# A change to a kernel

A Trainium2 kernel in raw Bass. Each change is traced through the code before it is run; then its result is given, and at the end why.

## The inputs

The reference program's inputs, by name, type and shape:

~~~text
x: float32 [1, 4096, 512]
ctx_1024: float32 [1, 3202, 512]
itok_BxS2_4_31999: int32 [1, 3202]
ctxb_2048x64: float32 [1, 3202, 64]
L0_xattn_A: float32 [64, 64]
L0_xattn_Bmat: float32 [512, 64]
L0_xattn_Cmat: float32 [64, 512]
L0_xattn_W_in: float32 [512, 512]
L0_xattn_b_in: float32 [512]
L0_xattn_W_qkv: float32 [1536, 512]
L0_xattn_b_qkv: float32 [1536]
L0_xattn_W_o: float32 [512, 512]
L0_xattn_b_o: float32 [512]
L0_xattn_W_prog: float32 [512, 64]
L0_xattn_b_prog: float32 [512]
L0_xattn_g1: float32 [512]
L0_xattn_beta1: float32 [512]
L0_xattn_g2: float32 [512]
L0_xattn_beta2: float32 [512]
~~~

## The kernel

This version passes the check below. Parts that the changes do not touch are left out, as marked.

~~~python
from contextlib import ExitStack
import concourse.bass as bass
from concourse import mybir
F32 = mybir.dt.float32
F32R = mybir.dt.float32r
I32 = mybir.dt.int32
ALU = mybir.AluOpType
ACT = mybir.ActivationFunctionType
AX_X = mybir.AxisListType.X
P = 128
T = 4096
KEYS = 3202
NT = -(-KEYS // P)
KPAD = NT * P
H = 512
FC = H // P
NH = 8
HD = H // NH
SD = 64
EPS = 1e-5
SCALE = HD ** -0.5
GT = 2
GW = GT * P
X_G = T // GW
C_G = KPAD // GW
NG = X_G + C_G
X_SLOTS = 8
OG_SLOTS = 3
LN_SLOTS = 4
QB = 512
QT = QB // P
PAIRS = NH // 2
# ... lines 33 to 53 stand in the diff
    return u > 0 and t % 2 == 1
def tiles_added(u):
    return NJ * max(u - 1, 0)
# ... lines 57 to 63 left out
def ctx_maxima(g):
    if g < 2:
        return []
    if g == C_G - 1:
        return [(0, m) for m in range(21, NM)]
    third = [(1, g - 3)] if 3 <= g < C_G - 2 else [(0, 20)] if g == C_G - 2 else []
# ... lines 70 to 76 stand in the diff
def projected(n):
    return 4 * (n + 1) if n < X_G else 4 * X_G + 6 * (n + 1 - X_G)
def x_slot(n):
# ... lines 80 to 84 left out
def unit(w):
    return w % BLOCKS, PAIR_ORDER[w // BLOCKS]
# ... lines 87 to 96 left out
def b_sum(u, t):
    return 16 * (len(B_TILES) * u + B_TILES.index(t) + 1)
def build(nc, x, ctx, ctxb, w_qkv_t, w_o_t, w_in, bmat, w_prog_t, a_t, cmat, cols, bo_rows, b_prog, out):
    es = ExitStack()
    with es:
        base = -(-nc.sbuf_base // 32) * 32
        es.enter_context(nc.sbuf_tensor("arena", [P, 53200], F32))
        def at(name, shape, offset, dt=F32):
            return nc.alloc_sbuf_tensor_at(name, shape, dt, offset=base + 4 * offset)
        def sem(name):
# ... lines 107 to 112 stand in the diff
        VV = PAIRS * 2 * KPAD
        RR = VV + NT * H
        kk = at("kk", [P, PAIRS, 2, KPAD], 0, F32R)
        v = at("v", [P, NT, H], VV)
        w3 = at("w3", [P, 3, FC, H], VV)
        win_sb = at("win_sb", [P, FC, H], VV + 12 * H)
        b_sb = at("b_sb", [P, FC, SD], VV + 16 * H)
        x_slots = [at("xs0", [P, GT, H], RR + 10240)] \
            + [at(f"xs{i}", [P, GT, H], VV + (18 + 2 * i) * H) for i in (1, 2, 3)] \
            + [at(f"xs{i}", [P, GT, H], (i + 2) * KPAD - 1280) for i in (4, 5)] \
# ... lines 123 to 127 left out
        def wq(lo):
            return kk[:, 0, lo, 0:FC * H].rearrange("p (c n) -> p c n", c=FC)
# ... lines 130 to 133 left out
        qh = [at("qh0", [P, QB], RR + 11264, F32R)] + [at(f"qh{i}", [P, QB], RR + QB * (i - 1), F32R) for i in (1, 2)]
        ql = [at(f"ql{i}", [P, QB], RR + 1024 + QB * i, F32R) for i in (0, 1)]
        sh = [at(f"sh{i}", [P, QB], RR + 2048 + QB * i, F32R) for i in (0, 1)]
        pt = [at(f"pt{i}", [P, 2 * QB], RR + 3072 + 2 * QB * i) for i in range(4)] \
# ... lines 138 to 145 stand in the diff
        acca = [at("acca0", [P, 2 * QB], RR + 9216), at("acca1", [P, 2 * QB], 3072)]
        ost = at("ost", [P, 2, QB], RR + 10240, F32R)
        mx_row = at("mx_row", [P, 2, QT], RR + 11776)
        mx_part = [at("mx_part0", [P, QT, 2, 7], RR + 12032), at("mx_part1", [P, QT, 2, 7], RR + 11784)]
        shift_row = at("shift_row", [2 * QT, P], RR + 11840, F32R)
        qx = at("qx", [P, QB], RR + 12096, F32R)
        oraw = at("oraw", [P, QB], RR + 12096)
        lnb = at("lnb", [P, 64], RR + 11968)
# ... lines 154 to 162 left out
        ones = at("ones", [P, HD], RR + 12864)
        w_u = at("w_u", [P, FC, SD], RR + 12928)
        col = at("col", [P, 8, FC], RR + 13184)
        small = at("small", [P, 48], RR + 13216)
        stats = small[:, 0:12].rearrange("p (t s) -> p t s", t=GT)
        mv = small[:, 12:16].rearrange("p (t s) -> p t s", t=GT)
        ve = small[:, 16:18]
        yi = small[:, 18:20].bitcast(I32)
        ya = at("ya", [P, LN_SLOTS, GT], RR + 11776)
# ... lines 172 to 178 stand in the diff
        og = at("og", [P, OG_SLOTS, 2, FC, GW], 6656, F32R)
        xb = at("xb", [P, 2, GT, H], 16896)
        bo = at("bo", [P, H], 18944)
        bvb = at("bvb", [P, FC, P], 19456)
        x1_first = at("x1_first", [P, 10 * GT, H], 19968)
        x1_last = at("x1_last", [P, 6 * GT, H], 0)
# ... lines 185 to 219 left out
        ps = es.enter_context(nc.psum_tensor("ps", [P, 8, 512], F32))
        cols_loaded = sem("cols_loaded"); w_loaded = [sem("wq_loaded"), sem("wk_loaded"), sem("wv_loaded")]
        win_loaded = sem("win_loaded")
        consts = sem("consts"); ones_set = sem("ones_set")
        bias_mm = sem("bias_mm"); bias_ready = sem("bias_ready")
        wu_mm = sem("wu_mm"); wu_raw = sem("wu_raw"); cu_mm = sem("cu_mm"); wu_ready = sem("wu_ready")
        wq_hi = sem("wq_hi"); wq_lo = sem("wq_lo"); w_scaled = sem("w_scaled"); wkv_hi = sem("wkv_hi"); wkv_lo = sem("wkv_lo")
        xs_loaded = [sem(f"xs_loaded_{i}") for i in range(X_SLOTS)]
        ln_step = sem("ln_step"); ln_ready = sem("ln_ready"); normed = sem("normed"); turned = sem("turned")
        n_hi = sem("n_hi"); n_ready = sem("n_ready"); proj_done = sem("proj_done")
        q_hi = sem("q_hi"); q_ready = sem("q_ready"); q_stored = [sem("q_stored_0"), sem("q_stored_1")]
        k_stored = sem("k_stored"); k_loaded = sem("k_loaded")
# ... lines 232 to 238 stand in the diff
        den_taken = sem("den_taken"); den8_loaded = sem("den8_loaded"); rden_ready = sem("rden_ready")
        rden_stored = sem("rden_stored"); rdenb_loaded = sem("rdenb_loaded"); o_taken = sem("o_taken"); o_scaled = sem("o_scaled")
        o_hi = sem("o_hi"); o_lo = sem("o_lo"); o_stored = sem("o_stored")
        wo_loaded = sem("wo_loaded"); bo_loaded = sem("bo_loaded"); wo_hi = sem("wo_hi"); wo_lo = sem("wo_lo")
        bvb_ready = sem("bvb_ready"); bo_mm = sem("bo_mm"); bo_ready = sem("bo_ready")
        og_loaded = [sem(f"og_loaded_{i}") for i in range(OG_SLOTS)]; x2_loaded = [sem("x2_loaded_0"), sem("x2_loaded_1")]
        xb_ready = sem("xb_ready"); y_done = sem("y_done"); x1_ready = sem("x1_ready")
        ln2_ready = sem("ln2_ready"); normed2 = sem("normed2"); n2_turned = sem("n2_turned"); n2t_ready = sem("n2t_ready")
        u_done = sem("u_done"); u_ready = sem("u_ready")
        mod_loaded = sem("mod_loaded"); cb_summed = sem("cb_summed"); mean_mm = sem("mean_mm"); mean_ready = sem("mean_ready")
        mod_mm = sem("mod_mm"); mod_ready = sem("mod_ready")
        c_cleared = sem("c_cleared"); c_hi = sem("c_hi"); c_ready = sem("c_ready")
        z_done = sem("z_done"); silu_done = sem("silu_done"); st_ready = sem("st_ready")
        u_low_ready = sem("u_low_ready"); v_cleared = sem("v_cleared"); v_started = sem("v_started"); seq_set = sem("seq_set"); seq_hi = sem("seq_hi"); seq_lo = sem("seq_lo"); cmp_step = sem("cmp_step"); sums_done = sem("sums_done"); flag_ready = sem("flag_ready"); tick = sem("tick")
        seq_z = sem("seq_z"); seq_silu = sem("seq_silu"); seq_st = sem("seq_st")
        s_hi = sem("s_hi"); s_lo = sem("s_lo"); f_done = sem("f_done"); f_added = sem("f_added"); stored = sem("stored")
# ... lines 255 to 260 left out
        def _(sp):
            def load_xs(n):
                wait(sp, turned, 2 * (x_before(n) + 1))
                src = x.rearrange("(g t p) f -> g p t f", p=P, t=GT)[n] if n < X_G \
                    else ctx.rearrange("(g t p) f -> g p t f", p=P, t=GT)[n - X_G]
                sp.dma_start(xs(n)[:, :, :], src).then_inc(xs_loaded[x_slot(n)], 16)
# ... lines 267 to 278 left out
            def store_k(g):
                for p in (0, 1):
                    sp.wait_ge(k_ready, FC * g + PAIR_ORDER.index(p) + 1)
                    keys = slice(g * GW, (g + 1) * GW)
                    sp.dma_start(k_scratch[p][:, :, keys], kk[:, p, :, keys].bitcast(F32)).then_inc(k_stored, 16)
            def send_shift(w):
                sp.wait_ge(shift_ready, w + 1)
                wait(sp, sh_loaded, 16 * (w - 1))
                wait(sp, shb_loaded, 16 * (w - 2))
                sp.dma_start(m_scratch[w % 2].rearrange("h (q k) -> (h q) k", k=P), shift_row[:, :].bitcast(F32)).then_inc(sh_stored, 16)
                sp.wait_ge(sh_stored, 16 * (w + 1))
                sp.dma_start(sh[w % 2][0:HD + 1:HD, :].bitcast(F32), m_scratch[w % 2]).then_inc(sh_loaded, 16)
            def spread_shift(w):
                wait(sp, shifted, tiles_added(w - 1))
                sp.dma_start(shb[w % 2][:, :, :], m_scratch[w % 2:w % 2 + 1].to_broadcast([P, 2, QB])).then_inc(shb_loaded, 16)
# ... lines 294 to 303 stand in the diff
                for h in (0, 1):
                    sp.dma_start(rdenb[HD * h:HD * (h + 1), :], r_scratch[u % 2, h:h + 1].to_broadcast([HD, QB]))\
                        .then_inc(rdenb_loaded, 16)
            def load_k(pi, part):
                sp.wait_ge(k_stored, 32 * C_G)
# ... lines 309 to 324 left out
            for n in range(X_SLOTS, NG):
# ... lines 326 to 328 left out
                if n == X_SLOTS + X_G + 1:
# ... lines 330 to 333 left out
                    sp.dma_start(qx[:, :].bitcast(F32), q_scratch[b, 0, p]).then_inc(qx_loaded, 16)
                if n - X_SLOTS - 1 >= X_G:
                    store_k(n - X_SLOTS - 1 - X_G)
            for g in range(NG - X_SLOTS - 1 - X_G, C_G - 1):
                store_k(g)
            sp.wait_ge(proj_done, projected(NG - 1) - 2)
            load_ql(0)
            for w in (1, 2):
                load_qh(w)
# ... lines 343 to 348 stand in the diff
                sp.dma_start(o_scratch[b].rearrange("l c p k -> c p l k")[p], ost[:, :, :].bitcast(F32)).then_inc(o_stored, 16)
            def load_og(d):
                for lo in (0, 1):
                    src = o_scratch[d // 2, lo].rearrange("c p k -> p c k")[:, :, (d % 2) * GW:(d % 2 + 1) * GW]
                    sp.dma_start(og[:, d % OG_SLOTS, lo].bitcast(F32), src).then_inc(og_loaded[d % OG_SLOTS], 16)
# ... lines 354 to 356 left out
            sp.wait_ge(k_stored, 32 * C_G)
            for u in range(UNITS):
                wait(sp, scored, NT * u)
# ... lines 360 to 371 left out
                if u == UNITS - 1:
                    sp.wait_ge(o_stored, 16 * (UNITS - BLOCKS + 1))
                    sp.wait_ge(shifted, tiles_added(UNITS - 1))
# ... lines 375 to 380 stand in the diff
                    send_shift(u + 1)
                    spread_shift(u + 1)
                if u > 0:
                    store_o(u - 1)
                if u == UNITS - 1:
                    sp.wait_ge(bo_mm, 1)
# ... lines 387 to 392 stand in the diff
                        sp.wait_ge(o_stored, 16 * (UNITS - BLOCKS + d // 2 + 1))
                    load_og(d)
# ... lines 395 to 415 left out
        def _(pool):
            nc.gpsimd.memset(ident[:, :], 0.0).then_inc(consts, 1)
            pool.wait_ge(consts, 1)
# ... lines 419 to 428 stand in the diff
            for w in (1, 2):
                pool.wait_ge(bias_mm, w + 1)
# ... lines 431 to 441 left out
            def add_tile(u, t):
                n, acc = NT * u + t, accp[u % 2]
                pool.wait_ge(exped, n + 1)
                if t == 0:
                    wait(pool, added_a[u % 2], 16 * (len(A_TILES) + 1) * (u // 2))
                    nc.gpsimd.tensor_copy(acc[:, :], pt[n % PT_SLOTS][:, :]).then_inc(added_p, 1)
                else:
                    pool.wait_ge(added_p, p_sum(u, t) - 1)
                    nc.gpsimd.tensor_tensor(acc[:, :], acc[:, :], pt[n % PT_SLOTS][:, :], ALU.add).then_inc(added_p, 1)
            def send_a(u, t):
                n, acc = NT * u + t, acca[u % 2]
                pool.wait_ge(exped, n + 1)
                if t == A_TILES[0]:
                    wait(pool, sum_spread, u - 1)
                    nc.gpsimd.dma_start(acc[:, :], pt[n % PT_SLOTS][:, :]).then_inc(added_a[u % 2], 16)
                else:
                    pool.wait_ge(added_a[u % 2], a_sum(u, t) - 16)
                    nc.gpsimd.dma_start(acc[:, :], pt[n % PT_SLOTS][:, :], accum_op=ALU.add).then_inc(added_a[u % 2], 16)
            def send_b(u, t):
                n = NT * u + t
                pool.wait_ge(exped, n + 1)
                if t == B_TILES[0]:
                    wait(pool, added_p, P_SUMS * u)
                    nc.gpsimd.dma_start(accb[:, :], pt[n % PT_SLOTS][:, :]).then_inc(added_b, 16)
                else:
                    pool.wait_ge(added_b, b_sum(u, t) - 16)
                    nc.gpsimd.dma_start(accb[:, :], pt[n % PT_SLOTS][:, :], accum_op=ALU.add).then_inc(added_b, 16)
            def add_b(u):
                acc = accp[u % 2]
                pool.wait_ge(added_b, 16 * len(B_TILES) * (u + 1))
                pool.wait_ge(added_p, P_SUMS * (u + 1) - 1)
                nc.gpsimd.tensor_tensor(acc[:, :], acc[:, :], accb[:, :], ALU.add).then_inc(added_p, 1)
            def send_sum(u):
# ... lines 475 to 483 stand in the diff
                nc.gpsimd.tensor_tensor(ost[:, 1], oraw[:, :], ost[:, 0].bitcast(F32), ALU.subtract).then_inc(o_lo, 1)
            def add_bias(d):
                pool.wait_ge(x2_loaded[d % 2], 16 * (d // 2 + 1))
                for t in range(GT):
                    ins = nc.gpsimd.tensor_tensor(xb[:, d % 2, t], xb[:, d % 2, t], bo[:, :], ALU.add)
                ins.then_inc(xb_ready, 1)
            for u in range(UNITS):
                for t in range(NT):
                    if t in A_TILES:
# ... lines 493 to 500 stand in the diff
                        low_o(u - 1)
                    if t == 23 and u == UNITS - 1:
                        pool.wait_ge(bo_ready, 1)
                        for d in (0, 1):
                            add_bias(d)
                add_b(u)
# ... lines 507 to 512 stand in the diff
                    low_o(UNITS - 1)
            for d in range(X_G):
# ... lines 515 to 518 left out
        def _(act):
            def norm(n):
                act.wait_ge(ln_ready, n + 1)
                for t in range(GT):
                    ins = nc.scalar.activation(xs(n)[:, t], xs(n)[:, t], ACT.Identity,
                                               bias=nmr1[:, n // 2 % 2, n % 2 * GT + t:n % 2 * GT + t + 1],
                                               scale=ya1[:, n // 2 % 2, n % 2 * GT + t:n % 2 * GT + t + 1])
# ... lines 526 to 533 left out
            def high_q(n, chunks):
                wait(act, q_stored[n % 2], 32 * (n // 2))
                if n == 0:
                    act.wait_ge(bias_ready, 1)
                for c in chunks:
                    act.wait_ge(proj_done, projected(n - 1) + (c + 1))
                    nc.scalar.activation(q_stage(n % 2, 0)[:, c], ps[:, 2 + c, 0:GW], ACT.Identity,
                                         bias=bqkv[:, 0, c:c + 1]).then_inc(q_hi, 1)
            def take_v(g, t):
                act.wait_ge(proj_done, projected(X_G + g - 1) + ((1, 4)[t] if g < C_G - 1 else (5, 6)[t]))
                nc.scalar.activation(v[:, GT * g + t], ps[:, 7, :], ACT.Copy).then_inc(v_ready, 1)
            def high_k(g, i):
                c = PAIR_ORDER[i]
                act.wait_ge(proj_done, projected(X_G + g - 1) + ((2, 3, 5, 6)[i] if g < C_G - 1 else i + 1))
                nc.scalar.activation(kk[:, c, 0, g * GW:(g + 1) * GW], ps[:, 2 + i % 3, 0:GW], ACT.Identity,
                                     bias=bqkv[:, 1, c:c + 1]).then_inc(k_hi, 1)
            def shift(w):
                act.wait_ge(max_turned, w + 1)
                wait(act, sh_stored, 16 * w)
                nc.scalar.activation(shift_row[:, :], ps[0:2 * QT, turn_bank(w), 0:P], ACT.Copy, scale=-1.0)\
                    .then_inc(shift_ready, 1)
            act.wait_ge(cols_loaded, 16)
            act.wait_ge(w_loaded[0], 16)
            for c in range(FC):
                nc.scalar.activation(wq(0)[:, c], w3[:, 0, c], ACT.Identity, scale=g1[:, c:c + 1]).then_inc(wq_hi, 1)
# ... lines 559 to 561 left out
            for n in range(NG):
# ... lines 563 to 568 left out
                if n < X_G:
                    high_q(n, range(2 if n == 0 else 0, FC))
                    if 5 <= n < 13:
                        w, c = divmod(n - 5, FC)
                        act.wait_ge(w_scaled, n - 4)
                        nc.scalar.activation(wkv[:, w, 0, c], w3[:, w + 1, c], ACT.Copy).then_inc(wkv_hi, 1)
# ... lines 575 to 588 left out
            for i in range(FC):
                high_k(C_G - 1, i)
            shift(0)
            for t in range(GT):
                take_v(C_G - 1, t)
            def exp_tile(u, t):
                n = NT * u + t
                if added(u, t):
                    act.wait_ge(shifted, tiles_added(u) + t // 2 + 1)
# ... lines 598 to 606 stand in the diff
                    else:
                        act.wait_ge(added_p, p_sum(v_, t_))
                elif n >= 4:
                    act.wait_ge(k_stored, 32 * C_G)
# ... lines 611 to 627 stand in the diff
                wait(act, o_stored, 16 * u)
                nc.scalar.activation(ost[:, 0], oraw[:, :], ACT.Copy).then_inc(o_hi, 1)
            for u in range(UNITS):
                for j in range(NJ):
                    exp_tile(u, 2 * j)
                    exp_tile(u, 2 * j + 1)
# ... lines 634 to 639 stand in the diff
                    if j == TURN_STEP and u + 1 < UNITS:
                        shift(u + 1)
                    if u == UNITS - 2 and j in (3, 5, 7, 9):
                        c = (j - 3) // 2
                        act.wait_ge(wo_loaded, 16)
                        nc.scalar.activation(wo_hl[:, 0, c], wo_raw[:, c], ACT.Copy).then_inc(wo_hi, 1)
            take_o(UNITS - 1)
            def norm2(d):
                act.wait_ge(ln2_ready, d + 1)
                wait(act, n2_turned, 2 * (d - 1))
                for t in range(GT):
                    ins = nc.scalar.activation(xn[:, d % 2, t], x1(d)[:, t], ACT.Identity,
                                               bias=nmr[:, d % LN_SLOTS, t:t + 1], scale=ya[:, d % LN_SLOTS, t:t + 1])
                ins.then_inc(normed2, 1)
            def take_n2(d):
                wait(act, u_done, d // 2)
# ... lines 656 to 659 left out
            def take_u(i):
# ... lines 661 to 667 left out
                for a in (0, 1):
                    d = 2 * i + a
                    ins = nc.scalar.activation(u_high[SD:2 * SD, d * GW:(d + 1) * GW], ps[SD * a:SD * (a + 1), 6, 0:GW],
                                               ACT.Identity, bias=cu[a])
                ins.then_inc(u_ready, 1)
            norm2(0)
            for d in range(X_G):
                if d + 1 < X_G:
                    norm2(d + 1)
                if d > 0 and d % 2 == 0:
                    take_u(d // 2 - 1)
# ... lines 679 to 684 stand in the diff
                    act.wait_ge(v_cleared, 1)
                    nc.scalar.activation(v_steps[:, SCAN_FROM, :], v_steps[:, 0, :], ACT.Silu).then_inc(v_started, 1)
                if d == 13:
                    act.wait_ge(mod_ready, 1)
                    act.wait_ge(c_cleared, 1)
                    for rows in (slice(0, SD), slice(SD, 2 * SD)):
                        nc.scalar.activation(c1[rows, :], c_aug[0:SD, :], ACT.Copy)
                    nc.scalar.activation(c2[SD:SD + 1, :], c_aug[SD:SD + 1, :], ACT.Copy).then_inc(c_hi, 1)
# ... lines 693 to 704 left out
            def high_s(d):
                src = s_all[0:SD, d * GW:(d + 1) * GW]
# ... lines 707 to 713 left out
            with act.If(good == 0):
                nc.scalar.activation(su_seq[0:SD, :], u_high[SD:2 * SD, :], ACT.Copy).then_inc(seq_set, 1)
# ... lines 716 to 726 left out
        def _(dve):
# ... lines 728 to 751 left out
            def norm_scale(first, last):
                a, b = first % 2 * GT, last % 2 * GT + GT
                wait(dve, normed, first // 2 * 2 - 2)
# ... lines 755 to 782 left out
            def low_k(g, i):
                c = PAIR_ORDER[i]
                dve.wait_ge(k_hi, FC * g + (i + 1))
                nc.vector.scalar_tensor_tensor(out=kk[:, c, 1, g * GW:(g + 1) * GW], in0=ps[:, 2 + i % 3, 0:GW],
                                               scalar=bqkv[:, 1, c:c + 1],
                                               in1=kk[:, c, 0, g * GW:(g + 1) * GW].bitcast(F32),
                                               op0=ALU.add, op1=ALU.subtract).then_inc(k_ready, 1)
            def take_max(w, m):
                if m == 0:
                    wait(dve, max_ready, w - 1)
# ... lines 793 to 797 left out
                else:
                    a = 2 * (m - (NM - 2))
                    nc.vector.tensor_reduce(mx_part[w % 2][:, a:a + 2, :, 6].rearrange("p q h -> p h q"),
                                            ps[:, b:b + 2, 0:2 * TAIL_N].rearrange("p h (q k) -> p h q k", q=2),
                                            AX_X, ALU.max).then_inc(max_taken, 1)
            def row_max(w):
                dve.wait_ge(max_taken, NM * (w + 1) if w else M_EARLY)
                wait(dve, max_turned, w)
# ... lines 806 to 818 left out
            nc.vector.tensor_tensor(bqkv[:, 0], ps[:, 7, 0:FC], bq, ALU.add).then_inc(bias_ready, 1)
# ... lines 820 to 822 left out
            for n in range(NG):
# ... lines 824 to 833 left out
                if n < X_G:
# ... lines 835 to 846 left out
                    if n == 5:
                        dve.wait_ge(bias_mm, 3)
                        nc.vector.tensor_tensor(bqkv[:, 1:3], ps[:, 7, FC:3 * FC].rearrange("p (w c) -> p w c", w=2),
                                                col[:, 5:7, :], ALU.add).then_inc(bias_ready, 1)
# ... lines 851 to 860 left out
            for i in range(FC):
                take_max(*ctx_maxima(C_G - 1)[i])
                low_k(C_G - 1, i)
            take_max(*ctx_maxima(C_G - 1)[FC])
            row_max(0)
            def add_shift(u, t):
                b = 2 * (t % 2)
                if t == 1:
                    dve.wait_ge(shb_loaded, 16 * u)
                dve.wait_ge(scored, NT * u + t)
# ... lines 871 to 879 stand in the diff
                    .then_inc(wo_lo, 1)
            for u in range(UNITS):
                for j in range(NJ):
                    todo = maxima_of(u, j)
                    for w, m in todo[:1]:
                        take_max(w, m)
                    if added(u, 2 * j + 1):
# ... lines 887 to 893 stand in the diff
                    if u == UNITS - 1 and j < 3:
                        low_wo(j)
                    if u == UNITS - 1 and j == 4:
                        nc.vector.tensor_copy(bvb[:, :, :], bqkv[:, 2, :].rearrange("p (c o) -> p c o", o=1)
                                              .to_broadcast([P, FC, P])).then_inc(bvb_ready, 1)
                    if u == UNITS - 1 and j == 5:
                        low_wo(3)
                    if u == UNITS - 1 and j == 8:
                        dve.wait_ge(bo_mm, 1)
                        dve.wait_ge(bo_loaded, 16)
                        nc.vector.tensor_tensor(bo[:, :], ps[:, 4, :], bo[:, :], ALU.add).then_inc(bo_ready, 1)
            def project(d):
# ... lines 906 to 911 left out
                wait(dve, normed2, d - LN_SLOTS + 1)
                layernorm(d % LN_SLOTS, lambda t: x1(d)[:, t, :], ln2_ready)
            for d in range(X_G):
# ... lines 915 to 917 left out
                if d == 11:
                    dve.wait_ge(o_scaled, UNITS)
# ... lines 920 to 931 left out
                if d == 14:
                    dve.wait_ge(mod_mm, 1)
                    nc.vector.tensor_tensor(c_aug[SD:SD + 1, :], ps[0:1, 7, :], bp[:, :], ALU.add).then_inc(mod_ready, 1)
# ... lines 935 to 941 left out
            nc.vector.tensor_tensor(ends, v_steps[:, LCH - 1, :], u_steps[:, LCH - 1, :], ALU.add).then_inc(cmp_step, 1)
# ... lines 943 to 945 left out
            for k in range(LCH):
# ... lines 947 to 949 left out
                nc.vector.tensor_tensor(s_steps[:, k, :], v_steps[:, k, :], u_steps[:, k, :], ALU.add).then_inc(st_ready, 1)
# ... lines 951 to 953 left out
            nc.vector.tensor_reduce(flag_f[:, 0:1], ps[0:1, 2, 0:NCH], AX_X, ALU.max).then_inc(cmp_step, 1)
# ... lines 955 to 958 left out
            with dve.If(good == 0):
# ... lines 960 to 962 left out
                nc.vector.tensor_tensor(s_all[0:SD, :], v_seq, u_high[SD:2 * SD, :], ALU.add).then_inc(seq_st, 1)
# ... lines 964 to 968 left out
            for d in range(X_G):
                for t in range(GT):
                    dve.wait_ge(f_done, GT * d + (t + 1))
                    nc.vector.tensor_tensor(x1(d)[:, t, :], ps[:, 4 + 2 * (d % 2) + t, :],
                                            x1(d)[:, t, :], ALU.add).then_inc(f_added, 1)
        @block.tensor
        def _(pe):
            mm = nc.tensor.matmul
            PASSES = [(k, a, b) for k in range(FC) for a, b in ((0, 0), (0, 1), (1, 0))]
            def turn(n):
                pe.wait_ge(normed, n + 1)
                wait(pe, n_ready, 2 * n)
# ... lines 981 to 986 left out
            def bias(w, columns):
# ... lines 988 to 994 left out
            def project_q(n, chunks):
                pe.wait_ge(n_ready, 2 * (n + 1))
                for c in chunks:
                    wait(pe, q_ready, FC * (n - 1) + (c + 1))
# ... lines 999 to 1002 left out
            def project_v(n, t):
                g = n - X_G
                wait(pe, v_ready, GT * g + t)
# ... lines 1006 to 1009 left out
            def project_k(n, i):
# ... lines 1011 to 1013 left out
                wait(pe, k_ready, FC * g + 1 if i == 3 else FC * (g - 1) + (4, 2, 3)[i])
                for j, (k, a, b) in enumerate(PASSES):
                    ins = mm(ps[:, 2 + i % 3, 0:GW], wkv[:, 0, a, k, c * P:(c + 1) * P], n_part(n % 2, b)[:, k],
                             start=(j == 0), stop=(j == len(PASSES) - 1))
                ins.then_inc(proj_done, 1)
            def maxima(w, m):
# ... lines 1020 to 1026 stand in the diff
                p, q = k_slot(w), qx if (w, m) in EARLY and w else qh[w % 3]
                for h in (0, 1):
                    r = slice(HD * h, HD * (h + 1))
                    bank = max_bank(w, m) + h
                    if m < NM - 2:
                        a = QB * (m // QT)
                        ins = mm(ps[:, bank, :], q[r, (m % QT) * P:(m % QT + 1) * P], kk[r, p, 0, a:a + QB],
# ... lines 1034 to 1040 left out
            def early_maxima(pairs):
                for w, m in pairs:
                    pe.wait_ge(k_ready, FC * (C_G - 1 if m >= NM - 2 else 2 * (m // QT) + 1) + 1)
                    maxima(w, m)
            def turn_max(w):
                pe.wait_ge(max_ready, w + 1)
                wait(pe, den_taken, w - 1)
                if w == 0:
                    pe.wait_ge(n_ready, 2 * NG)
                nc.tensor.transpose(ps[0:2 * QT, turn_bank(w), 0:P], mx_row[:, :, :].rearrange("p h q -> p (h q)"), ident[:, :])\
                    .then_inc(max_turned, 1)
# ... lines 1052 to 1111 left out
            pe.wait_ge(k_ready, FC * C_G)
            pe.wait_ge(v_ready, GT * C_G)
            pe.wait_ge(shift_ready, 1)
            pe.wait_ge(ones_set, 2)
            rows = (slice(0, HD), slice(HD, 2 * HD))
            def open_tile(u, t):
# ... lines 1118 to 1120 left out
                wait(pe, exped, NT * u + t - 1)
            def shift_scores(u, t, first):
                if t == 0:
                    pe.wait_ge(sh_loaded, 16 * (u + 1))
# ... lines 1125 to 1138 left out
            def score_tile(u, t):
                open_tile(u, t)
                shift_scores(u, t, True)
# ... lines 1142 to 1154 stand in the diff
                if u + 1 < UNITS:
                    pe.wait_ge(shift_ready, u + 2)
                for i in range(4):
                    ins = mm(ps[32 * i:32 * (i + 1), 7, 0:QB // 2], ones[:, 0:32],
                             acca[u % 2][:, i * QB // 2:(i + 1) * QB // 2], start=True, stop=True)
                ins.then_inc(sum_spread, 1)
            def bias_o():
                pe.wait_ge(bvb_ready, 1)
                pe.wait_ge(wo_loaded, 16)
                pe.wait_ge(max_taken, NM * UNITS)
# ... lines 1165 to 1205 left out
            def project(d, t):
                pe.wait_ge(og_loaded[d % OG_SLOTS], 32 * (d // OG_SLOTS + 1))
                wait(pe, x1_ready, GT * (d - 1) + (t + 1))
# ... lines 1209 to 1213 left out
            def turn2(d):
                pe.wait_ge(normed2, d + 1)
                wait(pe, n2t_ready, 2 * d)
# ... lines 1217 to 1222 left out
            def finish(i):
                pe.wait_ge(n2t_ready, 4 * (i + 1))
                wait(pe, u_ready, i)
                if i == 0:
                    pe.wait_ge(o_taken, UNITS)
                for k in range(FC):
                    for a in (0, 1):
                        ins = mm(ps[SD * a:SD * (a + 1), 6, 0:GW], w_u[:, k, :], nt[:, a, k],
                                 start=(k == 0), stop=(k == FC - 1))
                ins.then_inc(u_done, 1)
            pe.wait_ge(wo_lo, FC)
            pe.wait_ge(bo_ready, 1)
            for d in range(OG_SLOTS):
                project(d, 0)
                project(d, 1)
            for d in range(X_G):
# ... lines 1239 to 1258 left out
            for k in range(SCAN_FROM, SCAN_TO):
                for h, c in scan_halves():
                    wait(pe, silu_done, 2 * (k - 1 - SCAN_FROM) + (h + 1))
# ... lines 1262 to 1280 left out
            for d in range(X_G):
                pe.wait_ge(s_lo, d + 1)
                for t in range(GT):
                    wait(pe, f_added, GT * (d - 2) + (t + 1))
# ... lines 1285 to 1322 left out
~~~

## The check

Each version is built for the chip and then run in the instruction-level simulator with its race detector on. The run must end, and the outputs must be finite and agree with the reference within bounds. A version can fail by a data race, a semaphore race, a deadlock, NaN or inf, wrong values, a read of memory that it has not written, or a refusal by the build. The simulator fills memory that was never written with NaN and refuses most reads of bytes that still belong to an earlier tile.

## Change 1, to the kernel above

~~~diff
--- before.py
+++ after.py
@@ -33,21 +33,22 @@
 BLOCKS = T // QB
 UNITS = BLOCKS * PAIRS
 NJ = NT // 2
-PAD_SCORE = -2.0 ** 100
 TAIL = 6 * QB
 TAIL_N = KEYS - TAIL
 NM = 6 * QT + 2
 M_LEAD = 4
 M_EARLY = NM + 2 * M_LEAD
+M_ORDER = [*range(2 * M_LEAD), NM - 2, NM - 1, *range(2 * M_LEAD, NM - 2)]
 def maxima_of(u, j):
     first = M_EARLY + 2 * (NJ * u + j)
-    return [(i // NM, i % NM) for i in range(first, min(first + 2, NM * UNITS))]
+    return [(i // NM, M_ORDER[i % NM]) for i in range(first, min(first + 2, NM * UNITS))]
 TURN_STEP = NJ - M_LEAD
 PAIR_ORDER = [2, 3, 0, 1]
 K_PARTS = 4
 A_TILES = [1, 5, 9, 13, 17, 21, 24]
 B_TILES = [3, 7, 11, 15, 19]
-P_TILES = [t for t in range(NT) if t not in A_TILES + B_TILES]
+P_TILES = [t for t in range(NT - 1) if t not in A_TILES + B_TILES]
+TAIL_KEYS = KEYS - (NT - 1) * P
 P_SUMS = len(P_TILES) + 1
 PT_SLOTS = 6
 def added(u, t):
@@ -70,7 +71,7 @@
     return [(0, 2 * (g - 2)), (0, 2 * (g - 2) + 1)] + third
 EARLY = [p for g in range(C_G) for p in ctx_maxima(g)]
 def nth_max(w, m):
-    return EARLY.index((w, m)) if (w, m) in EARLY else NM * w + m
+    return EARLY.index((w, m)) if (w, m) in EARLY else NM * w + M_ORDER.index(m)
 def wait(eng, sem, value):
     if value > 0:
         eng.wait_ge(sem, value)
@@ -107,6 +108,8 @@
             return es.enter_context(nc.semaphore(name))
         q_scratch = nc.dram_tensor("q_scratch", [BLOCKS, 2, PAIRS, P, QB], F32).ap()
         k_scratch = nc.dram_tensor("k_scratch", [2, P, 2, KPAD], F32).ap()
+        t_scratch = nc.dram_tensor("t_scratch", [2, TAIL_KEYS, 2 * QB], F32).ap()
+        v_scratch = nc.dram_tensor("v_scratch", [TAIL_KEYS, H], F32).ap()
         m_scratch = nc.dram_tensor("m_scratch", [2, 2, QB], F32).ap()
         r_scratch = nc.dram_tensor("r_scratch", [2, 2, QB], F32).ap()
         o_scratch = nc.dram_tensor("o_scratch", [BLOCKS, 2, PAIRS, P, QB], F32).ap()
@@ -138,8 +141,10 @@
             + [at(f"pt{i}", [P, 2 * QB], 2 * QB * (i - 4)) for i in (4, 5)]
         accp = [at(f"accp{i}", [P, 2 * QB], RR + 7168 + 2 * QB * i) for i in (0, 1)]
         rdenb = at("rdenb", [P, QB], 2048)
-        den8 = at("den8", [P, 8], 2560)
-        rden8 = at("rden8", [P, 8], 2568)
+        tailb = at("tailb", [P, TAIL_KEYS, QB], 2048)
+        den8 = at("den8", [P, 1 + TAIL_KEYS, 8], RR + 11968)
+        rden8 = at("rden8", [P, 8], RR + 11992)
+        v_tail = at("v_tail", [P, PAIRS, TAIL_KEYS], RR + 12000)
         den_sb = at("den_sb", [P, QB], 6144)
         shb = [at("shb0", [P, 2, QB], 8704), at("shb1", [P, 2, QB], 4096)]
         accb = at("accb", [P, 2 * QB], 5120)
@@ -172,7 +177,6 @@
         yb = small[:, 24:26]
         nmr = at("nmr", [P, LN_SLOTS, GT], RR + 11784)
         cu = [small[0:SD, 30:31], small[SD:2 * SD, 30:31]]
-        pad = small[:, 31:32]
         bqkv = small[:, 32:44].rearrange("p (w c) -> p w c", w=3)
         wo_raw = at("wo_raw", [P, FC, H], 10752)
         wo_hl = at("wo_hl", [P, 2, FC, H], 12800, F32R)
@@ -232,7 +236,9 @@
         v_ready = sem("v_ready"); k_hi = sem("k_hi"); k_ready = sem("k_ready")
         qh_loaded = [sem(f"qh_loaded_{i}") for i in range(3)]; ql_loaded = [sem(f"ql_loaded_{i}") for i in range(2)]
         max_done = sem("max_done"); max_taken = sem("max_taken"); max_ready = sem("max_ready")
-        max_turned = sem("max_turned"); shift_ready = sem("shift_ready"); qx_loaded = sem("qx_loaded"); sh_loaded = sem("sh_loaded")
+        max_turned = sem("max_turned"); shift_ready = sem("shift_ready"); qx_loaded = sem("qx_loaded"); v_tail_stored = sem("v_tail_stored"); v_tail_loaded = sem("v_tail_loaded")
+        tail_stored = sem("tail_stored"); tail_loaded = sem("tail_loaded"); tail_scaled = sem("tail_scaled"); tail_added = sem("tail_added")
+        den_summed = sem("den_summed"); sh_loaded = sem("sh_loaded")
         scored = sem("scored"); sh_stored = sem("sh_stored"); shb_loaded = sem("shb_loaded")
         shifted = sem("shifted"); exped = sem("exped"); pv_done = sem("pv_done")
         added_a = [sem("added_a_0"), sem("added_a_1")]; added_b = sem("added_b"); added_p = sem("added_p"); sum_spread = sem("sum_spread")
@@ -294,10 +300,25 @@
             def fold_den(u):
                 sp.wait_ge(den_taken, u + 1)
                 for i in range(4):
-                    sp.dma_start(den8[32 * i:32 * (i + 1), :],
+                    sp.dma_start(den8[32 * i:32 * (i + 1), 0, :],
                                  den_sb[32 * i:32 * i + 1, 0:QB // 2].rearrange("o (p j) -> o p j", j=8)).then_inc(den8_loaded, 16)
+            def send_tail(u):
+                n = NT * u + NT - 1
+                sp.wait_ge(exped, n + 1)
+                wait(sp, tail_loaded, 32 * (u - 1))
+                wait(sp, den8_loaded, 80 * u)
+                sp.dma_start(t_scratch[u % 2], pt[n % PT_SLOTS][0:TAIL_KEYS, :]).then_inc(tail_stored, 16)
+                sp.wait_ge(tail_stored, 16 * (u + 1))
+                wait(sp, o_scaled, u)
+                for h in (0, 1):
+                    sp.dma_start(tailb[HD * h:HD * (h + 1), :, :],
+                                 t_scratch[u % 2:u % 2 + 1, :, h * QB:(h + 1) * QB].to_broadcast([HD, TAIL_KEYS, QB]))\
+                        .then_inc(tail_loaded, 16)
+                wait(sp, rden_ready, u)
+                sp.dma_start(den8[:, 1:1 + TAIL_KEYS, :], t_scratch[u % 2].rearrange("k (p j) -> p k j", j=8)).then_inc(den8_loaded, 16)
             def spread_rden(u):
                 sp.wait_ge(rden_ready, u + 1)
+                sp.wait_ge(tail_added, TAIL_KEYS * (u + 1))
                 sp.dma_start(r_scratch[u % 2].rearrange("h (p j) -> (h p) j", j=8), rden8[:, :]).then_inc(rden_stored, 16)
                 sp.wait_ge(rden_stored, 16 * (u + 1))
                 wait(sp, o_scaled, u)
@@ -343,6 +364,12 @@
             store_k(C_G - 1)
             sp.wait_ge(ones_set, 3)
             send_shift(0)
+            sp.wait_ge(v_ready, GT * C_G)
+            sp.dma_start(v_scratch, v[0:TAIL_KEYS, NT - 1, :]).then_inc(v_tail_stored, 16)
+            sp.wait_ge(v_tail_stored, 16)
+            for k in range(TAIL_KEYS):
+                for p in range(PAIRS):
+                    sp.dma_start(v_tail[:, p, k:k + 1], v_scratch[k, p * P:(p + 1) * P].rearrange("(p o) -> p o", o=1)).then_inc(v_tail_loaded, 16)
             def store_o(u):
                 b, p = unit(u)
                 sp.wait_ge(o_lo, u + 1)
@@ -375,6 +402,7 @@
                     for d in (0, 1):
                         load_og(d)
                 if u > 0:
+                    send_tail(u - 1)
                     fold_den(u - 1)
                     spread_rden(u - 1)
                 if u + 1 < UNITS:
@@ -387,6 +415,8 @@
                     sp.wait_ge(wo_lo, FC)
                     load_og(2)
             for d in range(2, X_G):
+                if d == 4:
+                    send_tail(UNITS - 1)
                 if d >= OG_SLOTS:
                     sp.wait_ge(y_done, GT * (d - OG_SLOTS + 1))
                     if d % 2 == 0:
@@ -419,10 +449,8 @@
             nc.gpsimd.affine_select(out=ident[:, :], in_=ident[:, :], compare_op=ALU.not_equal, fill=1.0,
                                     base=0, pattern=[[-1, P]], channel_multiplier=1).then_inc(consts, 1)
             nc.gpsimd.memset(ones[:, :], 1.0)
-            nc.gpsimd.memset(pad[:, :], PAD_SCORE)
             nc.gpsimd.memset(ones_row[:, :].bitcast(F32), 0.0).then_inc(ones_set, 1)
             pool.wait_ge(ones_set, 1)
-            nc.gpsimd.memset(pad[0:KEYS - (NT - 1) * P, :], 0.0)
             nc.gpsimd.memset(ones_row[0:1, :].bitcast(F32), 1.0)
             nc.gpsimd.memset(ones_row[HD:HD + 1, :].bitcast(F32), 1.0).then_inc(ones_set, 1)
             pool.wait_ge(ones_set, 2)
@@ -475,9 +503,15 @@
                 pool.wait_ge(added_p, P_SUMS * (u + 1))
                 pool.wait_ge(added_a[u % 2], a_sum(u, A_TILES[-1]))
                 nc.gpsimd.dma_start(acca[u % 2][:, :], accp[u % 2][:, :], accum_op=ALU.add).then_inc(added_a[u % 2], 16)
+            def add_tail(u):
+                pool.wait_ge(tail_scaled, u + 1)
+                pool.wait_ge(o_taken, u + 1)
+                for k in range(TAIL_KEYS):
+                    wait(pool, tail_added, TAIL_KEYS * u + k)
+                    nc.gpsimd.tensor_tensor(oraw[:, :], oraw[:, :], tailb[:, k, :], ALU.add).then_inc(tail_added, 1)
             def scale_o(u):
                 pool.wait_ge(rdenb_loaded, 32 * (u + 1))
-                pool.wait_ge(o_taken, u + 1)
+                pool.wait_ge(tail_added, TAIL_KEYS * (u + 1))
                 nc.gpsimd.tensor_tensor(oraw[:, :], oraw[:, :], rdenb[:, :], ALU.mult).then_inc(o_scaled, 1)
             def low_o(u):
                 pool.wait_ge(o_hi, u + 1)
@@ -493,8 +527,10 @@
                         send_a(u, t)
                     elif t in B_TILES:
                         send_b(u, t)
-                    else:
+                    elif t in P_TILES:
                         add_tile(u, t)
+                    if t == 10 and u > 0:
+                        add_tail(u - 1)
                     if t == 18 and u > 0:
                         scale_o(u - 1)
                     if t == 22 and u > 0:
@@ -507,6 +543,8 @@
                 send_sum(u)
             for d in range(2, X_G):
                 add_bias(d)
+                if d == 8:
+                    add_tail(UNITS - 1)
                 if d == 10:
                     scale_o(UNITS - 1)
                 if d == 12:
@@ -598,9 +636,12 @@
                 else:
                     act.wait_ge(scored, n + 2 if added(u, t + 1) else n + 1)
                 if n >= PT_SLOTS:
-                    act.wait_ge(pv_done, n - PT_SLOTS + 1)
                     v_, t_ = divmod(n - PT_SLOTS, NT)
-                    if t_ in A_TILES:
+                    if t_ < NT - 1:
+                        act.wait_ge(pv_done, (NT - 1) * v_ + t_ + 1)
+                    if t_ == NT - 1:
+                        act.wait_ge(tail_stored, 16 * (v_ + 1))
+                    elif t_ in A_TILES:
                         act.wait_ge(added_a[v_ % 2], a_sum(v_, t_))
                     elif t_ in B_TILES:
                         act.wait_ge(added_b, b_sum(v_, t_))
@@ -611,17 +652,25 @@
                 b = 2 * (t % 2)
                 src = ps[:, b:b + 2, :].rearrange("p a k -> p (a k)")
                 if t == NT - 1:
-                    nc.scalar.activation(pt[n % PT_SLOTS][:, :], src, ACT.Exp, bias=pad[:, 0:1], scale=SCALE)\
+                    nc.scalar.activation(pt[n % PT_SLOTS][0:TAIL_KEYS, :], src[0:TAIL_KEYS, :], ACT.Exp, scale=SCALE)\
                         .then_inc(exped, 1)
                 else:
                     nc.scalar.activation(pt[n % PT_SLOTS][:, :], src, ACT.Exp, scale=SCALE).then_inc(exped, 1)
             def take_o(u):
-                act.wait_ge(pv_done, NT * (u + 1))
+                act.wait_ge(pv_done, (NT - 1) * (u + 1))
                 wait(act, o_lo, u)
                 nc.scalar.activation(oraw[:, :], ps[:, 6, :], ACT.Copy).then_inc(o_taken, 1)
+            def scale_tail(u):
+                p = unit(u)[1]
+                if u == 0:
+                    act.wait_ge(v_tail_loaded, 16 * PAIRS * TAIL_KEYS)
+                act.wait_ge(tail_loaded, 32 * (u + 1))
+                for k in range(TAIL_KEYS):
+                    ins = nc.scalar.activation(tailb[:, k, :], tailb[:, k, :], ACT.Copy, scale=v_tail[:, p, k:k + 1])
+                ins.then_inc(tail_scaled, 1)
             def take_den(u):
                 act.wait_ge(sum_spread, u + 1)
-                wait(act, den8_loaded, 64 * u)
+                wait(act, den8_loaded, 80 * u)
                 nc.scalar.activation(den_sb[0:97, 0:QB // 2], ps[0:97, 7, 0:QB // 2], ACT.Copy).then_inc(den_taken, 1)
             def high_o(u):
                 act.wait_ge(o_scaled, u + 1)
@@ -634,6 +683,7 @@
                     if j == 0 and u > 0:
                         take_o(u - 1)
                     if j == 4 and u > 0:
+                        scale_tail(u - 1)
                         take_den(u - 1)
                     if j == 10 and u > 0:
                         high_o(u - 1)
@@ -679,6 +729,8 @@
                 take_n2(d)
                 if d == 0:
                     take_den(UNITS - 1)
+                if d == 4:
+                    scale_tail(UNITS - 1)
                 if d == 6:
                     high_o(UNITS - 1)
                 if d == 12:
@@ -871,9 +923,11 @@
                 nc.vector.tensor_tensor(ps[:, b:b + 2, :], ps[:, b:b + 2, :], shb[u % 2][:, :, :], ALU.add)\
                     .then_inc(shifted, 1)
             def invert(u):
-                dve.wait_ge(den8_loaded, 64 * (u + 1))
+                dve.wait_ge(den8_loaded, 80 * (u + 1))
                 wait(dve, rden_stored, 16 * u)
-                nc.vector.reciprocal(rden8[:, :], den8[:, :]).then_inc(rden_ready, 1)
+                nc.vector.tensor_reduce(rden8[:, :], den8[:, :, :].rearrange("p k j -> p j k"), AX_X, ALU.add).then_inc(den_summed, 1)
+                dve.wait_ge(den_summed, u + 1)
+                nc.vector.reciprocal(rden8[:, :], rden8[:, :]).then_inc(rden_ready, 1)
             def low_wo(c):
                 dve.wait_ge(wo_hi, c + 1)
                 nc.vector.tensor_tensor(wo_hl[:, 1, c], wo_raw[:, c], wo_hl[:, 0, c].bitcast(F32), ALU.subtract)\
@@ -887,7 +941,7 @@
                         add_shift(u, 2 * j + 1)
                     for w, m in todo[1:]:
                         take_max(w, m)
-                        if m == NM - 1:
+                        if m == M_ORDER[-1]:
                             row_max(w)
                     if u > 0 and j == 6:
                         invert(u - 1)
@@ -1020,7 +1074,7 @@
                 wait(pe, max_taken, nth_max(w, m))
                 if m == 0 and w == 1:
                     pe.wait_ge(qx_loaded, 16)
-                elif m == 0 or (w, m) == (1, 2 * M_LEAD):
+                elif m == 0 or (w, m) == (1, M_ORDER[2 * M_LEAD]):
                     pe.wait_ge(qh_loaded[w % 3], 16 * (w // 3 + 1))
                 if m == 0 and w % BLOCKS == 0 and w // BLOCKS >= 2:
                     pe.wait_ge(k_loaded, 16 * K_PARTS * (w // BLOCKS - 1))
@@ -1142,13 +1196,15 @@
                 scores(u, t, False, True)
             def pv(u, t):
                 n, p = NT * u + t, unit(u)[1]
+                if t == NT - 1:
+                    return
                 if t == 0:
                     wait(pe, o_taken, u)
                 pe.wait_ge(exped, n + 1)
                 for h in (0, 1):
                     f = P * p + HD * h
                     ins = mm(ps[HD * h:HD * (h + 1), 6, :], v[:, t, f:f + HD], pt[n % PT_SLOTS][:, h * QB:(h + 1) * QB],
-                             start=(t == 0), stop=(t == NT - 1))
+                             start=(t == 0), stop=(t == NT - 2))
                 ins.then_inc(pv_done, 1)
             def spread_sum(u):
                 pe.wait_ge(added_a[u % 2], 16 * (len(A_TILES) + 1) * (u // 2 + 1))
~~~

### Trace

1. Hunks in order.
 - Constants: `PAD_SCORE` goes. `M_ORDER` puts maxima 24 and 25 at positions 8 and 9. `P_TILES` loses tile 25, and `TAIL_KEYS` = 3202 − 3200 = 2.
 - `nth_max` follows `M_ORDER`.
 - DRAM: `t_scratch`, `v_scratch`.
 - SBUF: `tailb` at 2048, `den8`/`rden8`/`v_tail` at RR+11968..12008. `pad` goes.
 - New semaphores for the tail, for `v_tail` and for the denominator sum.
 - SP: `fold_den` slice, `send_tail`, an extra wait in `spread_rden`, loads of `v_tail`, and calls at unit u and at d == 4.
 - Pool: pad memsets go, `add_tail` at t == 10 and d == 8.
 - ACT: slot waits, two-row tail exp, `scale_tail`, den8 counts of 80.
 - DVE: a reduce before the reciprocal, and the `row_max` trigger.
 - PE: the qh wait index, and `pv` skips tile 25.

2. Maxima order. NM = 26, M_EARLY = 34. `M_ORDER` = 0..7, 24, 25, 8..23. `EARLY` holds (0,0..19), (1,0..7), (0,20) and (0,21..25), which is 34 entries. At u = 0, j = 0, i = 34 gives (1,24), and `nth_max` = 26+8 = 34, so the count continues. The qh wait names `(1, M_ORDER[8])` = (1,24), the first maximum of unit 1 that uses qh. The last position of unit w, i = 26w+25, falls at u = w−1, j = 8 as the second of its pair. `if m == M_ORDER[-1]` therefore sits in the right loop, one step before TURN_STEP = 9. `row_max` waits for NM*(w+1). Closed. `max_bank` is left out.

3. Layout. VV = 26624, RR = 39936. `tailb` spans 2048..3072: pt5 ends at 2048 and `acca1` starts at 3072. It covers `rdenb` (2048..2560). `den8` takes 24 words to RR+11992, `rden8` runs to 12000 and `v_tail` to 12008. `shift_row` ends at 11968 and `mx_part0` starts at 12032. All three lie in `lnb` (11968..12032). Is `lnb` still live? SP writes `v_tail` after `v_ready` 26, which follows the last `proj_done` and so all first-phase normalisation. The users of `lnb` are left out. The second phase has its own `ya` and `nmr` at RR+11776 and 11784.

4. Is `tailb` safe against `rdenb`? `send_tail(u)` does `wait(sp, o_scaled, u)`, so `scale_o(u-1)` has read `rdenb`. `spread_rden(u)` waits for `tail_added` 2(u+1) before it loads `rdenb`. ACT scales between `tail_loaded` and `tail_scaled`, and Pool reads after `tail_scaled`. Closed by those waits. At u = 0, `tailb` lies in pair 0's keys, and SP has waited for `k_stored, 32 * C_G`.

5. Tail slot. For u = 0, n = 25 and slot 1. Its next writer is n = 31, where divmod(25, 26) = (0,25): ACT waits for `tail_stored` 16. For t_ = 24, `pv_done` must be 25v+25, and 25 per unit is what `pv` posts. `take_o` waits for 25(u+1), the last with `stop=(t == NT - 2)`. Tile 25 has no Pool reader, as `elif t in P_TILES` excludes it. P_TILES has 25−7−5 = 13 tiles, so P_SUMS = 14; `add_b` waits for 14(u+1)−1. Only rows 0:2 of the slot are written and read. Closed.

6. Denominator layout. `den8[q, 0, j]` is column 8q+j of the 1024, from 32i+p with 256 columns per quarter. `"k (p j) -> p k j"` with j = 8 gives the same column. Four folds plus one tail DMA make 5·16 = 80. The tail DMA waits for `rden_ready` u, so the old sum has been read. The reduce views [P,8,3] and writes [P,8]. The reciprocal waits for `den_summed` u+1, the wait the Trainium skill asks for in its VectorE warning that DRAIN does not make a same-engine read-after-write safe. Closed.

7. Can increments mix? The skill's DMA page warns that two DMAs in flight on one semaphore can meet an earlier DMA's wait. For `den8_loaded`, SP waits for 80u before unit u's tail DMA, so unit u−1 is complete. For `tail_loaded`, unit u's pair is issued only after `o_scaled` u, which follows `tail_added`, `tail_scaled` and unit u−1's full count. `v_tail_loaded` is awaited only at its total, 16·4·2 = 128. `tail_stored` is awaited after each store. In `send_tail(u)` the wait `tail_loaded` 32(u−1) protects `t_scratch[u % 2]`; `den8_loaded` 80u covers its other reader. Closed for the printed calls.

8. Numerator. `v_tail[:, p, k]` holds V row 3200+k, column 128p+partition. `tailb` has head h on partitions 64h.., matching `oraw`. RAW: `v_tail` is awaited at u = 0. The two in-place adds are chained by `tail_added` 2u+k, with `o_taken` before. `scale_o` waits for 2(u+1). A [128,1] scale is an operand form that the ScalarE page gives for ACTIVATE; it does not say whether `Copy` restricts it. GpSimd touches only SBUF here. Values agree with the padded form, as the pad bias only zeroed the other 126 rows.

9. Cycles in a middle unit, u = 10. SP waits for `exped` 260, sends the tail, and needs `o_scaled` 9 and `rden_ready` 9, both from unit 9. ACT at j = 2 needs `tail_stored`, at j = 4 `tail_loaded`. Pool at t = 10 needs `tail_scaled`, which ACT posts at j = 4 after tile 9. DVE at j = 6 needs 80·10, which takes ACT's `take_den` at j = 4 and SP's fold. `spread_rden(9)` needs `tail_added` 20 and then feeds Pool at t = 18. Each arrow goes forward. Closed.

10. Last unit. `send_tail(31)` at d == 4 follows `y_done` 2 at d == 3. PE's first two projections need no `x1_ready`. ACT scales at d == 4, Pool adds at d == 8. Is `spread_rden(31)` on SP ahead of the x2 load that `add_bias(8)` needs? That would be a cycle. Those SP lines are left out, so it stays unproved.

11. The last tail lies in slot 831 % 6 = 3, at RR+6144..7168, and is read by SP only at d == 4. ACT enters the second phase after `take_o(31)` with no printed wait on `tail_stored`. Does a second-phase buffer lie there? Printed ones end at 30208 (`x1_first`), or lie at RR+10240 (`ost`) or at RR+11776 and above. `xn`, `nt` and `u_high` are placed in left-out lines. No overlap is shown. `tailb` 2048..3072 is exactly the d = 12 block of `x1_last`, and DVE waits for `o_scaled, UNITS` at d == 11; its `project(d)` call sites are left out.

12. Removed code. The pad memsets carried no increment and stood between increments kept as they were, so `ones_set` counts hold. `pv`'s missing `exped` wait for tile 25 is covered by `open_tile`'s `exped` NT*u+t−1 for bank reuse, and in the second phase by `normed2` from ACT. Other waits on `pv_done`, if any, are left out.

13. Weighing. No printed line yields a fault. The riskiest new access is `tailb` over `rdenb`, closed by `wait(sp, o_scaled, u)` and `sp.wait_ge(tail_added, TAIL_KEYS * (u + 1))`. What remains is the late read of pt3 against unprinted second-phase buffers (a race), then the last unit's SP order (a deadlock). The forecast is a pass with moderate confidence.

Verdict before the run: it passes the check (chance of passing: 64 in 100).

### Result

The version failed with a data race.

~~~text
PsumBankConflict: PSUM bank conflict (core 0): PE WRITE(ps) and the earlier Activation READ(ps) both use PSUM bank 2, partitions 0-31, and nothing orders them: the earlier instruction is Activation instruction #1293 and engine PE is only synchronized with Activation instructions through #1292.
Prior Instruction I-8934 : ACT Activation wait:S[added_b]>=2560 out=[dt.float32@pt3_74_set:[[1024, 2], [1, 1024]]] in=[dt.float32@ps_set+1024:[[4096, 2], [1, 1024]], 0, 0.125, 0] func=ActivationFunctionType.Exp  update:S[exped]++1
Current Instruction I-28248 :  PE Matmult wait:S[og_loaded_0]>=32 out=[dt.float32@ps_set+1024:[[4096, 128], [1, 512]]] in=[dt.float32r@wo_hl_107_set:[[4096, 128], [1, 512]], dt.float32r@og_108_set:[[6144, 128], [1, 128]]] start_tensor_calc=True stop_tensor_calc=False tile_size=(128, 128) tile_position=(0, 0) 
~~~

## Trying a fix

The prior instruction is the last Exp: `added_b` 2560 equals `b_sum(31, 19)`, the slot wait for tile 25 of unit 31. It writes pt3 (831 % 6) and reads banks 2 and 3, since `b = 2 * (t % 2)`. The current one is a second-phase projection into bank 2; its waits, `wo_lo`, `bo_ready` and `og_loaded_0`, do not follow that Exp. Step 12 counted on `open_tile`, which never follows the last unit, and on `normed2`, which comes after the first projections. `pv(31, 25)` used to make PE wait for `exped` 832; the change's early `return` skips this. The repair must restore the wait, not the matmuls. Placed before the return, it covers every later PE write, left-out ones included.

~~~diff
--- before.py
+++ after.py
@@ -1198,4 +1198,5 @@
                 n, p = NT * u + t, unit(u)[1]
                 if t == NT - 1:
+                    pe.wait_ge(exped, n + 1)
                     return
                 if t == 0:
~~~

PE again waits for `exped` 26(u+1) where the passing kernel waited, so bank 2 is free before any projection. No count moves, and the wait adds no cycle: tile 25's scores and the shift before them already preceded this point. The first fault may hide others: SP reads pt3 only at d == 4, left-out second-phase buffers may lie there, and the last unit's order of loads on SP is unproved. Those set the odds. Chance of passing: 70 in 100.

The patched version passed the check.

The run confirms the restored wait and answers the forecast's open points: no later race, and no deadlock in the last unit; the patched version was not run on a chip. The patch cures the fault and keeps the change whole. Only unit 31 needs the wait: for u < 31, `open_tile(u + 1, 1)` already waits for the same `exped` 26(u+1). One sentence of the try needs mending: for u > 0, `added(u, 25)` holds, so DVE's `add_shift` adds tile 25's shift after `scored`, not before the scores. That the wait adds no cycle rests on the passing kernel, which had it at the same place, and on this run.

## Why change 1 failed

The rule is the PSUM page's: two engines may not use one bank × quadrant at the same time, so something must order them. Before the change `pv`'s own wait did. Pool's `add_tile(31, 25)` waited for the same Exp, and its count reached PE through `spread_sum`; dropping tile 25 from `P_TILES` cut that path. The call of `spread_sum(31)` stands in left-out lines, so whether this second path came ahead of the first projection is not shown.

On a chip the hazard is real: the PSUM page gives a `PSUM_COLLISION` error, mostly wrong reads, and no arbitration.

The trace in hindsight. Step 12 went wrong. For u = 31, t = 25 the wait it quotes from `open_tile` is 830, which frees the banks from tile 23 and says nothing of tile 25's own read. `normed2` is awaited in `turn2`, while `for d in range(OG_SLOTS)` already issues `project(d, 0)` and `project(d, 1)`. Step 10 had noted that the first projections need no `x1_ready`. Step 5 saw that Pool no longer reads tile 25, but did not ask which order went with it. Step 13's list of what remains therefore misses this race, though the bank that `project` writes is known only from the message.

Step 9 holds if its units are read as loop passes: `o_scaled` 9 and `rden_ready` 9 are posted in pass u = 9, by `scale_o(8)` and `invert(8)`. The doubts of steps 10 and 11, SP order and the late read of pt3, stand in lines the patched version shares; it met neither a deadlock nor a race there.

To carry over. When a change removes a consumer of a tile, and its wait, recompute for each engine that relied on that wait the highest count of the producer's semaphore it still reaches, directly or through others, and compare it with what its next access to those PSUM banks needs, above all after the final loop trip.
